# Conditioned softmax attention block followed by a linear-attention block, per row

A Trainium2 kernel in raw Bass, and a series of changes to it. Each change is traced through the code, then its result is given.

The first phase normalises each row of `x`, projects it to queries, keys and values from high and low float32r parts, and runs softmax attention in four groups of four heads; the second phase runs linear attention and conditioned output projections. In the first phase every group is a step of 16 slots, in which tensor interleaves exponent scores, score maxima for the next group, projection quarters and transposes of the next row. Projections and transposes share two PSUM banks, `work_bank`: `uses_of` numbers the uses in slot order, tensor raises `work_full` as uses finish, and `take_bank` for number n waits until `work_read` is at least n − 1. Scalar computes the exponentials and high parts, vector the maxima, low parts and biases, pool adds probabilities, and sync moves the stacked queries, keys and shift rows by DMA. All order between engines comes from counted semaphores.

## The inputs

The reference program's inputs, by name, type and shape:

~~~text
x: float32 [16, 512, 512]
cond_2048: float32 [16, 1024]
mask_BxS_ff1: float32 [16, 512]
mask_BxSx1_fk1: float32 [16, 512, 1]
L0_cond_norm_w: float32 [512]
L0_cond_norm_b: float32 [512]
L0_cond_q_w: float32 [512, 512]
L0_cond_q_b: float32 [512]
L0_cond_k_w: float32 [512, 512]
L0_cond_k_b: float32 [512]
L0_cond_v_w: float32 [512, 512]
L0_cond_v_b: float32 [512]
L0_cond_emb_w: float32 [1024, 1024]
L0_cond_emb_b: float32 [1024]
L0_cond_sb_norm_w: float32 [512]
L0_cond_sb_norm_b: float32 [512]
L0_cond_out_w: float32 [512, 512]
L0_cond_out_b: float32 [512]
L1_cond_ln_w: float32 [512]
L1_cond_ln_b: float32 [512]
L1_cond_Wq: float32 [512, 512]
L1_cond_bq: float32 [512]
L1_cond_Wk: float32 [512, 512]
L1_cond_bk: float32 [512]
L1_cond_Wv: float32 [512, 512]
L1_cond_bv: float32 [512]
L1_cond_W_emb: float32 [1024, 1024]
L1_cond_b_emb: float32 [1024]
L1_cond_ln2_w: float32 [512]
L1_cond_ln2_b: float32 [512]
L1_cond_W_out: float32 [512, 512]
L1_cond_b_out: float32 [512]
~~~

## The kernel

This version passes the check below. Parts that the changes do not touch are left out, as marked.

~~~python
from contextlib import ExitStack
import concourse.bass as bass
from concourse import mybir
F32 = mybir.dt.float32
F32R = mybir.dt.float32r
ALU = mybir.AluOpType
ACT = mybir.ActivationFunctionType
AXX = mybir.AxisListType.X
P = 128
T = 512
D = 512
TT = T // P
KT = D // P
DH0 = 32
HG = P // DH0
NG = KT
SLOTS = TT * HG
LAG = 3
H0 = NG * HG
DH1 = 64
H1 = D // DH1
TE = 1024
CT = TE // P
EPS = 1e-5
BIG = 1000000.0
DMA = 16
ROWS_MAX = 98
ROWS_EXP = 100
B_ROWS = 2 * (TE // P + 2 * KT) + 3 * KT
def by_head(features):
    return features.rearrange("p (j m) -> p m j", j=HG)
def as_by_head(features):
    return features.rearrange("p (m j) -> p m j", j=HG)
def high_of_weight(act, raw, row_scale, hi, hi_done, src=lambda w: w, dst=lambda w: w):
    for kt in range(KT):
        if row_scale is None:
            act.activation(dst(hi[:, kt, :]), src(raw[:, kt, :]), ACT.Copy).then_inc(hi_done, 1)
        else:
            act.activation(dst(hi[:, kt, :]), src(raw[:, kt, :]), ACT.Copy, scale=row_scale[:, kt:kt + 1]
                           ).then_inc(hi_done, 1)
def low_of_weight(dve, raw, row_scale, hi, lo, hi_done, lo_done, src=lambda w: w, dst=lambda w: w):
    for kt in range(KT):
        dve.wait_ge(hi_done, kt + 1)
        high = dst(hi[:, kt, :].bitcast(F32))
        if row_scale is None:
            last = dve.tensor_tensor(dst(lo[:, kt, :]), src(raw[:, kt, :]), high, ALU.subtract)
        else:
            last = dve.scalar_tensor_tensor(out=dst(lo[:, kt, :]), in0=src(raw[:, kt, :]),
                                            scalar=row_scale[:, kt:kt + 1], in1=high,
                                            op0=ALU.mult, op1=ALU.subtract)
    last.then_inc(lo_done, 1)
class Shared:
    def __init__(self, nc, ctx, B):
        def sb(name, shape):
            return ctx.enter_context(nc.sbuf_tensor(name, shape, F32))
        self.ident = sb("ident", [P, P])
        self.film_a = [sb(f"film_a{i}", [P, KT, B]) for i in range(2)]
        self.film_b = [sb(f"film_b{i}", [P, KT, B]) for i in range(2)]
        self.mask1_col = sb("mask1_col", [P, TT, B])
        self.cols = sb("b_cols", [P, B_ROWS])
        self.eb = [self.cols[:, 16 * i:16 * i + 8] for i in range(2)]
        self.n2w = [self.cols[:, 16 * i + 8:16 * i + 12] for i in range(2)]
        self.n2b = [self.cols[:, 16 * i + 12:16 * i + 16] for i in range(2)]
        self.lnw, self.lnb, self.k_b = (self.cols[:, 32 + 4 * i:36 + 4 * i] for i in range(3))
def attention_phase(nc, shared, x, mask, mask1, norm_w, norm_b, q_w, q_b, k_w, k_b, v_w, v_b, cond, films, b_vectors,
                    yT_dram, sums_dram, mb_dram, mb1_dram):
    B = x.shape[0]
    with ExitStack() as ctx:
        def sb(name, shape, dt=F32):
            return ctx.enter_context(nc.sbuf_tensor(name, shape, dt))
        def bank(name):
            return ctx.enter_context(nc.psum_tensor(name, [P, 512], F32))
        def sem(name):
            return ctx.enter_context(nc.semaphore(name))
        w_hi = {n: sb(f"w{n}_hi", [P, KT, D], F32R) for n in "qkv"}
        w_lo = {n: sb(f"w{n}_lo", [P, KT, D], F32R) for n in "qkv"}
        q_stack = sb("q_stack", [P, NG, HG, T], F32R)
        k_stack = sb("k_stack", [P, NG, HG, T], F32R)
        probs = sb("probs", [P, TT, HG, T])
        probs_sum = sb("probs_sum", [P, HG, T])
        xT_hi = sb("xT_hi", [P, KT, T], F32R)
        xT_lo = sb("xT_lo", [P, KT, T], F32R)
        v_sb = sb("v_sb", [P, TT, D])
        x_sb = sb("x_sb", [P, TT, D])
        stage = {n: sb(f"{n}_stage", [P, 2, T], F32R) for n in "qk"}
        y_stage = sb("y_stage", [P, 2, T])
        sums_stage = sb("sums_stage", [P, T])
        negmax = sb("negmax", [P, SLOTS])
        shift = sb("shift", [SLOTS, 2, P], F32R)
        ident = shared.ident
        head_sel = sb("head_sel", [P, NG, DH0])
        small_rows = sb("small_rows", [2 * KT, P])
        small_cols = sb("small_cols", [P, 2 * KT])
        nw, nb = (small_cols[:, KT * i:KT * (i + 1)] for i in range(2))
        bias_cols = sb("bias_cols", [P, 2, NG])
        bias = {n: bias_cols[:, i, :] for i, n in enumerate("qk")}
        v_bias = sb("v_bias", [P, D])
        mask_col = sb("mask_col", [P, TT, B])
        raw_bias = probs_sum[:, 0:2, :]
        full_bias = probs_sum[:, 2:4, :]
        emb = [[part.rearrange("p c n -> p (c n)").rearrange("p (c n) -> p c n", c=2)
                for part in (x_sb[:, :, :], probs[:, 0, :, :], probs[:, 1, :, :], last)]
               for last in (v_sb[:, :, :], probs[:, 2, :, :])]
        cond_rows = v_sb[0:B, 0:2, :].rearrange("p a n -> p (a n)")
        b_rows = v_sb[0:B_ROWS, 2, 0:P]
        ones = y_stage[0:2, 0, :]
        condT = sb("condT", [P, CT, DH0])
        row_sel = sb("row_sel", [P, B])
        film_rows = raw_bias
        film_c = sb("film_c", [P, 2, KT, B])
        w_raw = {n: probs[:, i, :, :] for i, n in enumerate("qkv")}
        mb_full = probs[0:B, 3, 0, :]
        mb1_full = y_stage[0:B, 1, :]
        mask_full = sums_stage[0:B, :]
        mb = probs[0:B, 3, 1:3, :]
        nb_rep = probs[:, 3, 3, :].rearrange("p (k c) -> p k c", k=KT)
        stats = sb("stats", [P, TT, 6])
        mv = sb("mv", [P, TT, 2])
        var_eps = sb("var_eps", [P, TT])
        rstd = sb("rstd", [P, TT])
        minus_half = sb("minus_half", [P, TT])
        max_bank = [bank(f"max_bank{i}") for i in range(2)]
        exp_bank = [bank(f"exp_bank{i}") for i in range(2)]
        y_bank = bank("y_bank")
        sums_bank = bank("sums_bank")
        work_bank = [bank(f"work_bank{i}") for i in range(2)]
        ident_zero, ident_done = sem("ident_zero"), sem("ident_done")
        norm_in, bias_in, mask_in = sem("norm_in"), sem("bias_in"), sem("mask_in")
        cond_in, b_rows_in, emb_in = sem("cond_in"), sem("b_rows_in"), sem("emb_in")
        cond_act, cond_turned, condT_done = sem("cond_act"), sem("cond_turned"), sem("condT_done")
        film_full, film_copied, row_sel_done = sem("film_full"), sem("film_copied"), sem("row_sel_done")
        film_made, film_step = sem("film_made"), sem("film_step")
        ones_set, ones_in, head_sel_zero = sem("ones_set"), sem("ones_in"), sem("head_sel_zero")
        w_in = {n: sem(f"w{n}_in") for n in "qkv"}
        cols_made, cols_done = sem("cols_made"), sem("cols_done")
        nb_rep_done = sem("nb_rep_done")
        w_hi_done, w_split = {n: sem(f"w{n}_hi_done") for n in "qkv"}, sem("w_split")
        bias_made, bias_full, v_bias_done = sem("bias_made"), sem("bias_full"), sem("v_bias_done")
        bias_turned, bias_done = sem("bias_turned"), sem("bias_done")
        mb_step, mb_stored = sem("mb_step"), sem("mb_stored")
        x_in, ln_stats = sem("x_in"), sem("ln_stats")
        rstd_done, xhat_done = sem("rstd_done"), sem("xhat_done")
        work_full, work_read = sem("work_full"), sem("work_read")
        hi_done = sem("hi_done")
        stack_in = [sem(f"stack_in{g}") for g in range(NG)]
        shift_hi, shift_in = sem("shift_hi"), [sem(f"shift_in{g}") for g in range(NG)]
        max_full, max_done = sem("max_full"), sem("max_done")
        exp_full, exp_done = sem("exp_full"), sem("exp_done")
        probs_added, pv_done = sem("probs_added"), sem("pv_done")
        v_done, v_added = sem("v_done"), sem("v_added")
        y_read, y_stored = sem("y_read"), [sem(f"y_stored{i}") for i in range(2)]
        sums_full, sums_read, sums_stored = sem("sums_full"), sem("sums_read"), sem("sums_stored")
        def projections(g, last):
            early, late = (8, 9, 10, 11), (13, 14, 15, 15)
            pair = [("q", "q", (g + 2) % NG, (0, 1, 2, 3)), ("k", "k", (g + 2) % NG, (4, 5, 6, 7))]
            if g == 0:
                return pair + [("v2", "v", 2, early), ("v3", "v", 3, late)]
            if g == 1:
                return pair
            if last:
                return []
            if g == 2:
                return pair + [("q1", "q", 1, late)]
            return [("k", "k", 1, (0, 1, 2, 3)), ("v0", "v", 0, (5, 7, 8, 9)), ("v1", "v", 1, late)]
        X_TURNS = (8, 9, 11, 13)
        MAX_TURN = 12
        def uses_of(g, last):
            at = [(slots[0], name) for name, _, _, slots in projections(g, last)]
            if g == 1 and not last:
                at += [(k, f"x{tt}") for tt, k in enumerate(X_TURNS)]
            if not last or g < NG - 1:
                at += [(MAX_TURN, "m")]
            return [name for _, name in sorted(at)]
        FIRST_USES = [f"x{tt}" for tt in range(TT)] + ["q0", "k0", "q1", "k1", "m", "v0", "v1"]
        USES = sum(len(uses_of(g, False)) for g in range(NG))
        assert USES % 2 == 0
        def maxima(k):
            return range(min(k * 3 // 2, SLOTS), min((k + 1) * 3 // 2, SLOTS))
        def exp_of(b, g, k):
            if k >= LAG:
                return b, g, k - LAG
            return (b, g - 1, k - LAG + SLOTS) if g else (b - 1, NG - 1, k - LAG + SLOTS)
        def use(b, g, what, last=False):
            n = len(FIRST_USES) + sum(len(uses_of(h, last)) for h in range(g)) + uses_of(g, last).index(what)
            return n, b * USES + n
        def step_of(b, g):
            return b * NG + g
        STACK_DMAS = 2 * 3 + 1
        order = {n: dict(src=by_head, dst=as_by_head) if n in "qk" else {} for n in "qkv"}
        def add_probs(eng, s, mt, first=False):
            eng.wait_ge(exp_done, SLOTS * s + HG * (mt + 1))
            if mt == 1:
                if not first:
                    eng.wait_ge(sums_full, s)
                so_far = probs[:, 0, :, :]
            else:
                eng.wait_ge(probs_added, (TT - 1) * s + mt - 1)
                so_far = probs_sum[:, :, :]
            eng.tensor_tensor(probs_sum[:, :, :], so_far, probs[:, mt, :, :], ALU.add
                               ).then_inc(probs_added, 1)
        block = ctx.enter_context(nc.Block())
        @block.sync
        def _(sp):
            sp.dma_start(x_sb[:, :, :], x[0].rearrange("(t p) d -> p t d", p=P)).then_inc(x_in, DMA)
            for i, src in enumerate((norm_w, norm_b)):
                sp.dma_start(small_rows[KT * i:KT * (i + 1), :], src.rearrange("(t p) -> t p", p=P)
                             ).then_inc(norm_in, DMA)
            def load_weight(n, w):
                sp.dma_start(w_raw[n], w.rearrange("(t p) n -> p t n", p=P)).then_inc(w_in[n], DMA)
            def load_emb(i, part):
                sp.dma_start(emb[i][part], films[i][part * 2 * P:(part + 1) * 2 * P, :]
                             .rearrange("(c p) n -> p c n", p=P)).then_inc(emb_in, DMA)
            load_weight("q", q_w)
            sp.dma_start(mask_full, mask).then_inc(mask_in, DMA)
            sp.dma_start(mb1_full, mask1).then_inc(mask_in, DMA)
            load_weight("k", k_w)
            sp.dma_start(cond_rows, cond).then_inc(cond_in, DMA)
            for dst, src in ((raw_bias[:, 0, :], q_b), (raw_bias[:, 1, :], k_b), (v_bias[:, :], v_b)):
                sp.dma_start(dst, src.partition_broadcast(P)).then_inc(bias_in, DMA)
            load_weight("v", v_w)
            at = 0
            for v in b_vectors:
                n = v.shape[0] // P
                sp.dma_start(b_rows[at:at + n, :], v.rearrange("(t p) -> t p", p=P)).then_inc(b_rows_in, DMA)
                at += n
            sp.wait_ge(mb_step, 6)
            sp.dma_start(mb_dram, mb).then_inc(mb_stored, DMA)
            sp.dma_start(mb1_dram, mb1_full).then_inc(mb_stored, DMA)
            sp.wait_ge(mb_stored, 2 * DMA)
            def mask_rows(b, g):
                sp.dma_start(k_stack[96:98, g, :, :].bitcast(F32),
                             mb_dram[b].unsqueeze(1).broadcast_to([2, HG, T])).then_inc(stack_in[g], DMA)
            def stack(n, g):
                parts = {"q": (0, 1, 0), "k": (0, 0, 1)}[n]
                dst = {"q": q_stack, "k": k_stack}[n]
                for row, part in enumerate(parts):
                    sp.dma_start(dst[DH0 * row:DH0 * row + DH0, g, :, :].bitcast(F32),
                                 stage[n][:, part, :].bitcast(F32)).then_inc(stack_in[g], DMA)
            def shift_rows(b, g, count):
                sp.wait_ge(work_read, count)
                for part in range(2):
                    sp.dma_start(q_stack[ROWS_MAX + part:ROWS_MAX + part + 1, g, :, :].bitcast(F32),
                                 shift[:, part, :].bitcast(F32)).then_inc(shift_in[g], DMA)
            sp.wait_ge(ones_set, 1)
            for rows in (q_stack[96:98, :, :, :], k_stack[98:100, :, :, :]):
                sp.dma_start(rows.bitcast(F32).rearrange("p g j t -> p (g j) t"),
                             ones.unsqueeze(1).broadcast_to([2, NG * HG, T])).then_inc(ones_in, DMA)
            mask_rows(0, 0)
            mask_rows(0, 1)
            sp.wait_ge(work_full, TT)
            load_emb(0, 0)
            for i in range(2):
                sp.wait_ge(w_split, i + 1)
                sp.wait_ge(bias_made, i + 1)
                load_emb(0, 1 + i)
            sp.wait_ge(cols_made, 3)
            load_emb(0, 3)
            for g in range(2):
                for i, n in enumerate("qk"):
                    sp.wait_ge(work_read, TT + 2 * g + i + 1)
                    stack(n, g)
            sp.wait_ge(film_full, 1)
            sp.wait_ge(w_split, 3)
            sp.wait_ge(bias_made, 3)
            for part in range(4):
                load_emb(1, part)
            shift_rows(0, 0, FIRST_USES.index("m") + 1)
            def step(b, g, last=False, first=False):
                def copied(name):
                    sp.wait_ge(work_read, use(b, g, name, last)[1] + 1)
                has_next = not last or g < NG - 2
                s_b, s_g = (b, g + 2) if g + 2 < NG else (b + 1, g + 2 - NG)
                if has_next:
                    if not (first and g + 2 < NG):
                        sp.wait_ge(exp_full, SLOTS * (step_of(b, g) - 1))
                    mask_rows(s_b, s_g)
                if g == 2 and not last:
                    sp.wait_ge(work_full, use(b, 1, f"x{TT - 1}")[1] + 1)
                    if not (type(b) is int and b + 2 >= B):
                        load_x(b + 2)
                if has_next and g < NG - 1:
                    copied("q")
                    stack("q", s_g)
                if not (first and g == 0):
                    store_y(b, g - 1) if g else store_y(b - 1, NG - 1)
                if has_next:
                    copied("k")
                    stack("k", s_g)
                if g == 0 and not first:
                    store_sums(b - 1)
                if not last or g < NG - 1:
                    n_b, n_g = (b, g + 1) if g + 1 < NG else (b + 1, 0)
                    shift_rows(n_b, n_g, use(b, g, "m", last)[1] + 1)
                if g == 2 and not last:
                    copied("q1")
                    stack("q", 1)
            def load_x(b):
                sp.dma_start(x_sb[:, :, :], x[b].rearrange("(t p) d -> p t d", p=P)).then_inc(x_in, DMA)
            def store_y(b, g):
                sp.wait_ge(y_read, step_of(b, g) + 1)
                sp.dma_start(yT_dram[b].rearrange("(j g l) t -> g j l t", j=HG, g=NG)[g], y_stage[:, g % 2, :]).then_inc(y_stored[g % 2], DMA)
            def store_sums(b):
                sp.wait_ge(sums_read, b + 1)
                for j in range(HG):
                    sp.dma_start(sums_dram[b][NG * j:NG * j + NG, :], sums_stage[DH0 * j:DH0 * j + NG, :]
                                 ).then_inc(sums_stored, DMA)
            sp.wait_ge(film_full, 2)
            load_x(1)
            for g in range(NG):
                step(0, g, first=True)
            with sp.Fori(1, B - 2) as b:
                for g in range(NG):
                    step(b, g)
            for g in range(NG):
                step(B - 2, g)
            for g in range(NG):
                step(B - 1, g, last=True)
            store_y(B - 1, NG - 1)
            store_sums(B - 1)
            for i in range(2):
                sp.wait_ge(y_stored[i], DMA * B * NG // 2)
            sp.wait_ge(sums_stored, DMA * HG * B)
        @block.gpsimd
        def _(pool):
            pool.memset(minus_half[:, :], -0.5).then_inc(ident_zero, 1)
            pool.memset(ident[:, :], 0.0).then_inc(ident_zero, 1)
            pool.wait_ge(ident_zero, 2)
            pool.affine_select(out=ident[:, :], in_=ident[:, :], compare_op=ALU.not_equal, fill=1.0,
                               base=0, pattern=[[-1, P]], channel_multiplier=1).then_inc(ident_done, 1)
            def inverse_deviation(b):
                pool.wait_ge(ln_stats, 3 * (b + 1))
                if not (type(b) is int and b == 0):
                    pool.wait_ge(xhat_done, TT * b)
                pool.tensor_tensor(rstd[:, :], var_eps[:, :], minus_half[:, :], ALU.pow).then_inc(rstd_done, 1)
            def step(b, g, first=False, last=False):
                s = step_of(b, g)
                if last and g == NG - 1:
                    return
                add_probs(pool, s, 1, first)
                add_probs(pool, s, 2)
                if g == 0 and not last:
                    inverse_deviation(b + 1)
                add_probs(pool, s, 3)
            inverse_deviation(0)
            for g in range(NG):
                step(0, g, first=(g == 0))
            with pool.Fori(1, B - 1) as b:
                for g in range(NG):
                    step(b, g)
            for g in range(NG):
                step(B - 1, g, last=True)
        @block.tensor
        def _(pe):
            def three_passes(out, lhs, rhs):
                n = 0
                for kt in range(KT):
                    for a, c in ((0, 0), (0, 1), (1, 0)):
                        last = pe.matmul(out, lhs(a, kt), rhs(c, kt), start=(n == 0), stop=(n == 3 * KT - 1))
                        n += 1
                return last
            wq_parts = {n: (w_hi[n], w_lo[n]) for n in "qkv"}
            xT = (xT_hi, xT_lo)
            def take_bank(n):
                static, number = n
                if static >= 2:
                    pe.wait_ge(work_read, number - 1)
                return work_bank[static % 2][:, :]
            def project_quarter(what, g, out, kt, first, stop):
                for i, (a, c) in enumerate(((0, 0), (0, 1), (1, 0))):
# ... lines 370 to 381 left out
            def max_scores(b, g, m, first=False):
# ... lines 383 to 385 left out
                if not (first and m < 2):
                    pe.wait_ge(max_done, SLOTS * step_of(b, g) + m - 1)
                pe.matmul(max_bank[m % 2][:, :], q_stack[0:ROWS_MAX, g, j, nt * P:(nt + 1) * P],
                          k_stack[0:ROWS_MAX, g, j, :], start=True, stop=True).then_inc(max_full, 1)
            def transpose_max(b, g, number):
                out = take_bank(number)
                pe.wait_ge(max_done, SLOTS * (step_of(b, g) + 1))
                pe.transpose(out[0:SLOTS, 0:P], negmax[:, :], ident[:, :]).then_inc(work_full, 1)
            def exp_scores(b, g, k, first=False):
                mt, j = k // HG, k % HG
                if k == 0:
                    pe.wait_ge(shift_in[g], 2 * DMA * (b + 1))
                if not (first and k < 2):
                    pe.wait_ge(exp_done, SLOTS * step_of(b, g) + k - 1)
                pe.matmul(exp_bank[k % 2][:, :], k_stack[0:ROWS_EXP, g, j, mt * P:(mt + 1) * P],
                          q_stack[0:ROWS_EXP, g, j, :], start=True, stop=True).then_inc(exp_full, 1)
            def weigh_values(b, g, mt):
                s = step_of(b, g)
                pe.wait_ge(exp_done, SLOTS * s + HG * (mt + 1))
                pe.wait_ge(v_done, TT * b + mt + 1)
                if mt == 0 and not (type(s) is int and s == 0):
# ... lines 407 to 412 left out
            def sum_probs(b, g):
                s = step_of(b, g)
                pe.wait_ge(probs_added, (TT - 1) * (s + 1))
                if type(s) is int and s == 0:
                    pe.wait_ge(film_step, 2)
# ... lines 418 to 481 left out
            pe.wait_ge(cols_done, 3)
            for m in range(SLOTS):
                max_scores(0, 0, m, first=True)
                if m == 2:
# ... lines 486 to 509 left out
            def step(b, g, last=False, first=False):
                banks = {}
                has_next = not last or g < NG - 1
                n_b, n_g = (b, g + 1) if g + 1 < NG else (b + 1, 0)
                for k in range(SLOTS):
                    if not (first and g == 0 and k < LAG):
                        exp_slot(*exp_of(b, g, k), first and g == 0)
                    if first and g == 0 and k == LAG:
                        film_columns(1)
                    if has_next:
                        for m in maxima(k)[:1]:
                            max_scores(n_b, n_g, m)
                        if k == MAX_TURN:
                            transpose_max(n_b, n_g, use(b, g, "m", last))
                    for name, what, tile, slots in projections(g, last):
                        for kt in range(KT):
# ... lines 526 to 531 left out
                            project_quarter(what, tile, banks[name], kt, kt == 0, kt == KT - 1)
                    if g == 1 and not last and k in X_TURNS:
                        tt = X_TURNS.index(k)
                        pe.wait_ge(xhat_done, TT * (b + 1) + tt + 1)
                        transpose_x(tt, use(b, 1, f"x{tt}"))
# ... lines 537 to 544 left out
            for g in range(NG):
                step(B - 1, g, last=True)
            for e in range(SLOTS - LAG, SLOTS):
                exp_slot(B - 1, NG - 1, e)
            weigh_values(B - 1, NG - 1, TT - 1)
            sum_probs(B - 1, NG - 1)
        @block.scalar
        def _(act):
# ... lines 553 to 567 left out
            def exp(b, g, k, first=False):
                mt, j = k // HG, k % HG
                s = step_of(b, g)
                act.wait_ge(exp_full, SLOTS * s + k + 1)
                if j == 0 and not first:
                    act.wait_ge(pv_done, TT * (s - 1) + mt + 1)
                    act.wait_ge(probs_added, (TT - 1) * (s - 1) + max(mt, 1))
                act.activation(probs[:, mt, j, :], exp_bank[k % 2][:, :], ACT.Exp).then_inc(exp_done, 1)
            def copy_y(b, g):
                s = step_of(b, g)
                act.wait_ge(pv_done, TT * (s + 1))
                if not (type(b) is int and b == 0 and g < 2):
# ... lines 580 to 620 left out
            def step(b, g, last=False, first=False):
                for k in range(SLOTS):
                    if not (first and g == 0 and k < LAG):
                        exp_slot(*exp_of(b, g, k), first and g == 0)
                    for name, what, tile, slots in projections(g, last):
                        if k == slots[-1] and what in "qk":
# ... lines 627 to 630 left out
                            high_of(what, tile, number, static)
                    if g == 1 and not last and k in X_TURNS:
                        tt = X_TURNS.index(k)
                        static, number = use(b, 1, f"x{tt}")
                        high_of_x(tt, number, static)
# ... lines 636 to 646 left out
            for g in range(NG):
                step(B - 1, g, last=True)
            for e in range(SLOTS - LAG, SLOTS):
                exp_slot(B - 1, NG - 1, e)
            copy_y(B - 1, NG - 1)
            copy_sums(B - 1)
        @block.vector
        def _(dve):
# ... lines 655 to 681 left out
            def add_value_bias(b, mt, static, number):
                dve.wait_ge(work_full, number + 1)
                if not (type(b) is int and b == 0):
                    dve.wait_ge(pv_done, TT * (step_of(b, 0) - 1) + mt + 1)
                dve.tensor_tensor(v_sb[:, mt, :], work_bank[static % 2][:, :], v_bias[:, :], ALU.add
                                  ).then_inc(work_read, 1)
            def maximum(b, g, m):
                dve.wait_ge(max_full, SLOTS * step_of(b, g) + m + 1)
                dve.tensor_reduce(negmax[:, m:m + 1], max_bank[m % 2][:, :], AXX, ALU.max, negate=True
                                  ).then_inc(max_done, 1)
            def split_shift(b, g, static, number):
                s = step_of(b, g)
                dve.wait_ge(work_full, number + 1)
                if not (type(s) is int and s == 0):
                    p_b, p_g = (b, g - 1) if g else (b - 1, NG - 1)
                    dve.wait_ge(shift_in[p_g], 2 * DMA * (p_b + 1))
                dve.tensor_copy(shift[:, 0, :], work_bank[static % 2][0:SLOTS, 0:P]).then_inc(shift_hi, 1)
                dve.wait_ge(shift_hi, s + 1)
                dve.tensor_tensor(shift[:, 1, :], work_bank[static % 2][0:SLOTS, 0:P],
                                  shift[:, 0, :].bitcast(F32), ALU.subtract).then_inc(work_read, 1)
            dve.memset(ones, 1.0).then_inc(ones_set, 1)
# ... lines 703 to 770 left out
            n -= 1
            for m in range(SLOTS):
                maximum(0, 0, m)
                if m == 6:
# ... lines 775 to 797 left out
            HIGHS = 2 * NG + TT
# ... lines 799 to 801 left out
            def step(b, g, last=False):
                has_next = not last or g < NG - 1
                n_b, n_g = (b, g + 1) if g + 1 < NG else (b + 1, 0)
                for k in range(SLOTS):
                    if has_next:
                        for m in maxima(k):
# ... lines 808 to 811 left out
                    if g == 1 and not last and 3 <= k < 3 + TT:
                        normalise_x(b + 1, [k - 3])
                    if g == 1 and not last and k - 1 in X_TURNS:
                        tt = X_TURNS.index(k - 1)
                        low_of_x(tt, use(b, 1, f"x{tt}")[0], high_count(b, 1, f"x{tt}"))
                    if k == 11 and (g == 0 or (g == NG - 1 and not last)):
                        mt = 2 if g == 0 else 0
                        add_value_bias(b if g == 0 else b + 1, mt, *use(b, g, f"v{mt}", last))
                    if has_next and k == MAX_TURN:
                        split_shift(n_b, n_g, *use(b, g, "m", last))
                    if g == 0 and not last and k == 13:
# ... lines 823 to 837 left out
            for mt in range(1, TT):
                add_probs(dve, step_of(B - 1, NG - 1), mt)
def projection_phase(nc, shared, x, out0_w, out0_b, q_w, q_b, k_w, v_w, v_b, out1_w, out1_b, yT_dram, sums_dram,
                     mb_dram, out):
    B = x.shape[0]
    SILUS = KT - 1
    with ExitStack() as ctx:
        def sb(name, shape, dt=F32):
            return ctx.enter_context(nc.sbuf_tensor(name, shape, dt))
        def sem(name):
            return ctx.enter_context(nc.semaphore(name))
        WEIGHTS = ("out0", "q", "k", "v", "out1")
# ... lines 850 to 853 left out
        def tiles(area, i):
            return area[:, i, :].rearrange("p (t n) -> p t n", t=TT)
# ... lines 856 to 884 left out
        RING = 6
        work_bank = [ctx.enter_context(nc.psum_tensor(f"b_work{i}", [P, 512], F32)) for i in range(RING)]
        sums_bank = ctx.enter_context(nc.psum_tensor("b_sums_bank", [P, 512], F32))
        att_bank = ctx.enter_context(nc.psum_tensor("b_att_bank", [P, 512], F32))
# ... lines 889 to 909 left out
        TILES = 4
        ORDER = tiles_of("KLAVMSH") + [("Q", 0), ("Q", 1)] + tiles_of("C") + [("Q", 2), ("Q", 3)] + tiles_of("XJY")
        FIRST = "ASCX"
        def order_of(kind):
            return [u for u in ORDER if not (kind == "first" and u[0] in "LM" or kind == "last" and u[0] in FIRST)]
        PER_ROW = len(ORDER)
        assert PER_ROW % RING == 0
        def use(kind, b, what, tile):
            if kind == "start":
                n = TILES * FIRST.index(what) + tile
                return n, n
            if kind == "end":
                n = len(order_of("last")) + TILES * "LM".index(what) + tile
            else:
                n = order_of(kind).index((what, tile))
            n += TILES * len(FIRST) - (0 if kind == "first" else TILES * 2)
            return n, PER_ROW * b + n
# ... lines 927 to 943 left out
        def _(sp):
            def load_y(b):
                sp.dma_start(yT_sb, yT_dram[b].rearrange("(g p) t -> p g t", p=P)).then_inc(y_in, DMA)
                sp.dma_start(sums_sb[:, :], sums_dram[b]).then_inc(y_in, DMA)
            def load_x(b, tt):
                sp.dma_start(x_sb[:, tt, :], x[b][tt * P:(tt + 1) * P, :]).then_inc(x_in[tt], DMA)
            def load_mask_bias(b):
                sp.dma_start(mask_bias[:, :], mb_dram[b].partition_broadcast(P)).then_inc(mask_bias_in, DMA)
            def load_weight(n, w):
                sp.dma_start(w_raw[n], w.rearrange("(t p) n -> p t n", p=P)).then_inc(w_in[n], DMA)
            load_y(0)
            load_weight("out0", out0_w)
            load_weight("k", k_w)
            for tt in range(TT):
                load_x(0, tt)
            for n, v in (("out0", out0_b), ("q", q_b), ("v", v_b), ("out1", out1_b)):
                sp.dma_start(rows[n][:, :], v.partition_broadcast(P)).then_inc(rows_in, DMA)
            load_mask_bias(0)
            load_weight("v", v_w)
            load_weight("q", q_w)
            load_weight("out1", out1_w)
            sp.wait_ge(work_full, use("start", 0, "A", TT - 1)[1] + 1)
            load_y(1)
            def iteration(kind, b, more=True):
                if kind != "last":
                    for g in range(NG):
                        wait_read(sp, kind, b, "K", g)
                    load_mask_bias(b + 1)
                    if more:
                        sp.wait_ge(work_full, use(kind, b, "A", TT - 1)[1] + 1)
                        load_y(b + 2)
                for tt in range(TT + 1):
                    if kind != "first" and tt < TT:
                        store(kind, b, b - 1, tt)
                    if kind != "last" and tt:
                        sp.wait_ge(hat_done["x1"], TT * b + tt)
                        sp.wait_ge(result_biased, TT * b + tt)
                        load_x(b + 1, tt - 1)
            def store(kind, b, row, tt):
                wait_read(sp, kind, b, "M", tt)
                sp.dma_start(out[row][tt * P:(tt + 1) * P, :], result[:, tt, :]).then_inc(stored[tt], DMA)
            iteration("first", 0)
            with sp.Fori(1, B - 2) as b:
                iteration("mid", b)
            iteration("mid", B - 2, more=False)
            iteration("last", B - 1)
            for tt in range(TT):
                store("end", B - 1, B - 1, tt)
            for tt in range(TT):
                sp.wait_ge(stored[tt], DMA * B)
# ... lines 994 to 1143 left out
        def _(act):
            def silus(kind, b, what, film, row, count, tiles=range(KT)):
                for kt in tiles:
                    u = use(kind, b, what, kt)
                    act.wait_ge(work_full, u[1] + 1)
                    if kt == 0 and kind != "start":
                        act.wait_ge(sT_lo_done, count)
                    if kt == KT - 1:
                        act.wait_ge(sT_lo_done, count + 1)
                    act.activation(silu[:, kt % SILUS, :], bank(u), ACT.Silu, scale=film_columns(film_a[film], kt, row),
                                   bias=film_columns(film_b[film], kt, row)).then_inc(bank_read[u[0] % RING], 1)
            def copies(kind, b, what, dst, last_reader):
                for i in range(4):
                    u = use(kind, b, what, i)
                    act.wait_ge(work_full, u[1] + 1)
                    act.activation(dst(i), bank(u), ACT.Copy
                                   ).then_inc(bank_read[u[0] % RING] if last_reader else x1T_hi_done, 1)
            def high_of_w(n):
                act.wait_ge(w_in[n], DMA)
                high_of_weight(act, w_raw[n], None if n in ("out0", "out1") else shared.lnw, w_hi[n], w_hi_done[n])
            high_of_w("out0")
            high_of_w("k")
            silus("start", 0, "S", 0, 0, 0)
            for n in ("v", "q", "out1"):
                high_of_w(n)
            copies("start", 0, "X", lambda i: x1T_hi[:, i, :], False)
            def iteration(kind, b):
                for g in range(NG):
                    if g == NG - 1 and kind != "first":
                        silus(kind, b, "L", 1, b - 1, KT * 2 * b, range(0, 2))
                    act.wait_ge(k_max_done, NG * b + g + 1)
                    act.activation(ekT[:, g, :], ekT[:, g, :], ACT.Exp, bias=kmax[:, g:g + 1],
                                   accum_out=ksum[:, g:g + 1]).then_inc(k_exp_done, 1)
                if kind != "first":
                    silus(kind, b, "L", 1, b - 1, KT * 2 * b, range(2, KT))
                for tt in range(TT):
                    wait_read(act, kind, b, "V", tt)
                    act.activation(v_sb[:, tt, :], v_sb[:, tt, :], ACT.Copy, scale=mask_col[:, tt, bass.ds(b, 1)]
                                   ).then_inc(v_done, 1)
                if kind != "last":
                    silus(kind, b, "S", 0, b + 1, KT * (2 * b + 1))
                copies(kind, b, "H", lambda i: ek[:, i, :], True)
                for tt in range(TT):
                    act.wait_ge(q_shifted, TT * b + tt + 1)
                    act.activation(q_sb[:, tt, :], q_sb[:, tt, :], ACT.Exp).then_inc(q_exp_done, 1)
                if kind != "last":
                    copies(kind, b, "X", lambda i: x1T_hi[:, i, :], False)
                copies(kind, b, "J", lambda i: eqT[:, i, :], True)
            iteration("first", 0)
            with act.Fori(1, B - 1) as b:
                iteration("mid", b)
            iteration("last", B - 1)
            silus("end", B - 1, "L", 1, B - 1, KT * (2 * B - 1))
        @block.gpsimd
        def _(pool):
            def inverse_deviation(n, row):
                pool.wait_ge(ln_step[n], 3 * (row + 1))
                pool.tensor_tensor(rstd[n][:, :], var_eps[n][:, :], minus_half[:, :], ALU.pow).then_inc(rstd_done[n], 1)
            def low_of_silu(count):
                for kt in range(KT):
                    pool.wait_ge(sT_hi_done, count + kt + 1)
                    pool.tensor_tensor(sT_lo[:, kt, :], silu[:, kt % SILUS, :], sT_hi[:, kt, :].bitcast(F32), ALU.subtract
                                       ).then_inc(sT_lo_done, 1)
            def bias_x(row):
                for tt in range(TT):
                    pool.wait_ge(x_in[tt], DMA * (row + 1))
                    pool.tensor_tensor(x_sb[:, tt, :], x_sb[:, tt, :], rows["out0"][:, :], ALU.add).then_inc(x_biased, 1)
            def bias_result(row, tiles):
                for tt in tiles:
                    pool.wait_ge(hat_done["x1"], TT * row + tt + 1)
                    if not (type(row) is int and row == 0):
                        pool.wait_ge(stored[tt], DMA * row)
                    pool.tensor_tensor(result[:, tt, :], x_sb[:, tt, :], rows["out1"][:, :], ALU.add
                                       ).then_inc(result_biased, 1)
            pool.memset(minus_half[:, :], -0.5).then_inc(const_set, 1)
            pool.wait_ge(const_set, 1)
            inverse_deviation("y0", 0)
            low_of_silu(0)
            pool.wait_ge(rows_in, 4 * DMA)
            bias_x(0)
            inverse_deviation("x1", 0)
            pool.wait_ge(bias_made, 3)
            pool.memset(att_bd[:, :, :], 0.0).then_inc(const_set, 1)
            def iteration(kind, b):
                if kind != "first":
                    inverse_deviation("y1", b - 1)
                    low_of_silu(KT * 2 * b)
                if kind != "last":
                    inverse_deviation("y0", b + 1)
                bias_result(b, range(0, 3))
                if kind != "last":
                    low_of_silu(KT * (2 * b + 1))
                bias_result(b, range(3, TT))
                if kind != "last":
                    bias_x(b + 1)
                for tt in range(TT):
                    if tt == 2 and kind != "last":
                        inverse_deviation("x1", b + 1)
                    pool.wait_ge(q_max_done, TT * b + tt + 1)
                    q = q_sb[:, tt, :].rearrange("p (h d) -> p h d", h=H1)
                    pool.tensor_tensor(q, q, qmax[:, tt, :].unsqueeze(2).broadcast_to([P, H1, DH1]), ALU.add
                                       ).then_inc(q_shifted, 1)
            iteration("first", 0)
            with pool.Fori(1, B - 1) as b:
                iteration("mid", b)
            iteration("last", B - 1)
            inverse_deviation("y1", B - 1)
            low_of_silu(KT * (2 * B - 1))
# ... lines 1252 to 1423 left out
_NAMES = ["x", "cond_2048", "mask_BxS_ff1", "mask_BxSx1_fk1", "L0_cond_norm_w", "L0_cond_norm_b", "L0_cond_q_w",
# ... lines 1425 to 1428 left out
def build(nc, i, out):
    B = i["x"].shape[0]
    yT_dram = nc.dram_tensor("yT_scratch", (B, D, T), F32, kind="Internal").ap()
    sums_dram = nc.dram_tensor("sums_scratch", (B, NG * HG, T), F32, kind="Internal").ap()
    mb0_dram = nc.dram_tensor("mask_bias0_scratch", (B, 2, T), F32, kind="Internal").ap()
    mb1_dram = nc.dram_tensor("mask_bias1_scratch", (B, T), F32, kind="Internal").ap()
# ... lines 1435 to 1447 left out
def kernel(**inputs):
# ... lines 1449 to 1453 left out
    for name in _NAMES:
        a = np.ascontiguousarray(inputs[name])
        arrays[f"in_{name}"] = a
        aps[name] = nc.dram_tensor(f"in_{name}", a.shape, mybir.dt.from_np(a.dtype), kind="ExternalInput").ap()
    out = nc.dram_tensor("out_x", arrays["in_x"].shape, F32, kind="ExternalOutput").ap()
# ... lines 1459 to 1462 left out
~~~

## The check

Each version is built for the chip and then run in the instruction-level simulator with its race detector on. The run must end, and the outputs must be finite and agree with the reference within bounds. A version can fail by a data race (a PSUM bank conflict among them), a semaphore race, a deadlock, NaN or inf, wrong values, a read of memory that it has not written, or a refusal by the build. The simulator fills memory that was never written with NaN and refuses most reads of bytes that still belong to an earlier tile.

## Change 1, to the kernel above

~~~diff
--- before.py
+++ after.py
@@ -161,7 +161,7 @@
                 return []
             if g == 2:
                 return pair + [("q1", "q", 1, late)]
-            return [("k", "k", 1, (0, 1, 2, 3)), ("v0", "v", 0, (5, 7, 8, 9)), ("v1", "v", 1, late)]
+            return [("k", "k", 1, (0, 2, 4, 6)), ("v0", "v", 0, early), ("v1", "v", 1, late)]
         X_TURNS = (8, 9, 11, 13)
         MAX_TURN = 12
         def uses_of(g, last):
@@ -292,6 +292,7 @@
                     n_b, n_g = (b, g + 1) if g + 1 < NG else (b + 1, 0)
                     shift_rows(n_b, n_g, use(b, g, "m", last)[1] + 1)
                 if g == 2 and not last:
+                    sp.wait_ge(exp_full, SLOTS * step_of(b, g))
                     copied("q1")
                     stack("q", 1)
             def load_x(b):
~~~

The change spreads group 3's "k" quarters over slots 0, 2, 4 and 6, moves "v0" to `early`, and adds an `exp_full` wait before `stack("q", 1)`. Two things are to be checked: whether `add_value_bias` at `k == 11` reads "v0" only after its last quarter has raised `work_full`, and whether the added wait's count is reached without a DMA sync issues afterwards.

Group 3's uses now start at slots 0, 8, 12 and 13, so `uses_of` still gives k 27, "v0" 28, "m" 29, "v1" 30 in row 0. Tensor finishes "k" in slot 6, before "v0" opens `work_bank[0]` in slot 8, so no two of them are accumulated at once. Scalar's high part of "k" follows its `slots[-1]`, now slot 6. "v0" ends in slot 11 and `transpose_max` follows in slot 12. The 29th `work_full` increment is therefore that of "v0", and `add_value_bias` at `k == 11` waits for exactly `number + 1` = 29. It reads a finished bank. "v1", number 30, waits for 29 reads, and vector's slot 11, whose `pv_done` wait is as before, needs only tensor slots up to 11, so that closes no circle.

The added wait asks for `exp_full` ≥ 32 in row 0. Group 1's last exponent score is issued in slot 2 of group 2. Sync has already passed `shift_rows`, which waited for vector's read of "m" from slot 12 of the same group. By the Trainium skill's page "TensorE: Matmul & The Clock Gate" matmuls complete in program order, so the count is met before sync asks and no following DMA matters.

Verdict: it passes the check.

Result: the version passed the check.

## Change 2, to the kernel above

~~~diff
--- before.py
+++ after.py
@@ -162,7 +162,7 @@
             if g == 2:
                 return pair + [("q1", "q", 1, late)]
             return [("k", "k", 1, (0, 1, 2, 3)), ("v0", "v", 0, (5, 7, 8, 9)), ("v1", "v", 1, late)]
-        X_TURNS = (8, 9, 11, 13)
+        X_TURNS = (8, 9, 10, 14)
         MAX_TURN = 12
         def uses_of(g, last):
             at = [(slots[0], name) for name, _, _, slots in projections(g, last)]
@@ -292,6 +292,7 @@
                     n_b, n_g = (b, g + 1) if g + 1 < NG else (b + 1, 0)
                     shift_rows(n_b, n_g, use(b, g, "m", last)[1] + 1)
                 if g == 2 and not last:
+                    sp.wait_ge(exp_full, SLOTS * step_of(b, g))
                     copied("q1")
                     stack("q", 1)
             def load_x(b):
~~~

The change sets `X_TURNS` to `(8, 9, 10, 14)` and makes sync wait on `exp_full` before `stack("q", 1)`. Two things are to be checked: whether vector can free x0's `work_bank` for x2 at slot 10 without needing later tensor work, and whether x3, behind "m" and now in slot 14, gets its `low_of_x` in group 1 and in the order `work_read` counts.

In row 0 `uses_of` numbers group 1 as q 16, k 17, x0 18, x1 19, x2 20, "m" 21, x3 22. x2 in slot 10 takes the bank of x0, so `take_bank` waits for 19 reads, the last being x0's `low_of_x` at vector's `k == 9`. Before it vector takes maxima up to 13 and 14, the pair that `maxima(9)` assigns to slot 9, and scalar's `high_of_x` for x0 belongs to slot 8. Nothing there needs tensor's slot 10.

"m" in slot 12 needs 20 reads, ending with x1 at `k == 10`. x3 in slot 14 needs 21, ending with x2 at `k == 11`. Vector then runs `split_shift` at 12 and x3's `low_of_x` at 15, still inside `range(SLOTS)`, so reads 22 and 23 come in the numbered order and group 2's q and k find their banks.

The added wait asks row 0 for `exp_full` ≥ 32, reached in slot 2 of group 2. Sync has by then waited in `shift_rows` for that group's "m" from slot 12, so the count is already present.

Verdict: it passes the check.

Result: the version passed the check.

## Change 3, on top of change 2

~~~diff
--- before.py
+++ after.py
@@ -162,7 +162,7 @@
             if g == 2:
                 return pair + [("q1", "q", 1, late)]
             return [("k", "k", 1, (0, 1, 2, 3)), ("v0", "v", 0, (5, 7, 8, 9)), ("v1", "v", 1, late)]
-        X_TURNS = (8, 9, 10, 14)
+        X_TURNS = (8, 10, 13, 15)
         MAX_TURN = 12
         def uses_of(g, last):
             at = [(slots[0], name) for name, _, _, slots in projections(g, last)]
~~~

The change sets `X_TURNS` to `(8, 10, 13, 15)`, keeping the `exp_full` wait before `stack("q", 1)`. Two things are to be checked: whether the `k - 1 in X_TURNS` test in vector's `step` reaches every x tile within `range(SLOTS)`, and whether "m" at slot 12 falls between x1 and x2 on every engine, as `uses_of` numbers them.

Vector's `step` loops `for k in range(SLOTS)` with `SLOTS` 16, and issues `low_of_x` when `k - 1 in X_TURNS`. For `(8, 10, 13, 15)` that means `k` 9, 11, 14 and 16. The last lies outside the range, so x3's low part is never issued, whereas slot 14 of the version it starts from gave 15.

In row 0 group 1 is numbered x0 18, x1 19, "m" 20, x2 21, x3 22. Tensor transposes "m" in slot 12 between x1 and x2, and vector's `split_shift` at 12 lies between 11 and 14. That order agrees, so after group 1 `work_read` holds 22, the reads of numbers 0 to 21.

Group 2's quarters use `xT_lo`, whose x3 part would come with read 23, and number 24 asks `take_bank` for 23 as well. Tensor waits for vector; vector's `maximum` waits for tensor's `max_full`; sync's `copied("q")` wants 24, and its `exp_full` wait lies behind that. Row 1 would lose one more: number 43 asks for 42 where only 41 reads can exist. Nothing releases the circle.

Verdict: it deadlocks.

Result: the version deadlocked.

~~~text
DeadlockException: Deadlock detected!
simulate(): machine quiescent with 19 timeline(s) still parked — deadlock:
  core 0 I-1199: parked on SemWait { wait: SyncWait { sync_type: semaphore, id: 141, ant_name: Some("work_read"), wait_mode: sem_ge_imm, wait_value: Some(23), wait_reg: None }, receive_overhead_ns: 12 }
  core 0 I-151: parked on SemWait { wait: SyncWait { sync_type: semaphore, id: 141, ant_name: Some("work_read"), wait_mode: sem_ge_imm, wait_value: Some(24), wait_reg: None }, receive_overhead_ns: 0 }
  core 0 I-2930: parked on SemWait { wait: SyncWait { sync_type: semaphore, id: 154, ant_name: Some("exp_full"), wait_mode: sem_ge_imm, wait_value: Some(31), wait_reg: None }, receive_overhead_ns: 8 }
[cut]
~~~

## Change 4, on top of change 2

~~~diff
--- before.py
+++ after.py
@@ -162,7 +162,7 @@
             if g == 2:
                 return pair + [("q1", "q", 1, late)]
             return [("k", "k", 1, (0, 1, 2, 3)), ("v0", "v", 0, (5, 7, 8, 9)), ("v1", "v", 1, late)]
-        X_TURNS = (8, 9, 10, 14)
+        X_TURNS = (8, 10, 11, 13)
         MAX_TURN = 12
         def uses_of(g, last):
             at = [(slots[0], name) for name, _, _, slots in projections(g, last)]
~~~

The change sets `X_TURNS` to `(8, 10, 11, 13)`, so x1 and x2 are transposed in adjacent slots just before "m". Two things are to be checked: whether vector at `k == 12` runs `low_of_x` for x2 and then `split_shift`, in the order `uses_of` numbers them, and whether every `take_bank` wait on `work_read` can be met by vector work that needs no later tensor instruction.

With `(8, 10, 11, 13)` row 0's group 1 is numbered q 16, k 17, x0 18, x1 19, x2 20, "m" 21, x3 22. In vector's slot 12, `k - 1` is 11, so x2's `low_of_x` is issued; `split_shift` for `k == MAX_TURN` is printed below it. The reads of 20 and 21 therefore follow the numbering, and tensor transposes x2 in slot 11 and "m" in slot 12.

For the banks, x1 in slot 10 needs 18 reads, ending with k, whose quarters end in slot 7. x2 in slot 11 needs 19, ending with x0 at vector slot 9. "m" in slot 12 needs 20, ending with x1 at vector slot 11, whose transpose is tensor's slot 10. x3 in slot 13 needs 21, ending with x2 at vector slot 12, which uses slot 11's transpose and runs before `split_shift`.

The last maximum belongs to slot 10, so vector's slots 11 and 12 wait for no further scores. x3's `low_of_x` falls at `k == 14`, inside the step, and supplies read 23. Every bank wait looks only backwards.

Verdict: it passes the check.

Result: the version passed the check.

## Change 5, to the kernel above

~~~diff
--- before.py
+++ after.py
@@ -163,7 +163,7 @@
                 return pair + [("q1", "q", 1, late)]
             return [("k", "k", 1, (0, 1, 2, 3)), ("v0", "v", 0, (5, 7, 8, 9)), ("v1", "v", 1, late)]
         X_TURNS = (8, 9, 11, 13)
-        MAX_TURN = 12
+        MAX_TURN = 11
         def uses_of(g, last):
             at = [(slots[0], name) for name, _, _, slots in projections(g, last)]
             if g == 1 and not last:
@@ -292,6 +292,7 @@
                     n_b, n_g = (b, g + 1) if g + 1 < NG else (b + 1, 0)
                     shift_rows(n_b, n_g, use(b, g, "m", last)[1] + 1)
                 if g == 2 and not last:
+                    sp.wait_ge(exp_full, SLOTS * step_of(b, g))
                     copied("q1")
                     stack("q", 1)
             def load_x(b):
~~~

The change lowers `MAX_TURN` from 12 to 11 and adds an `exp_full` wait before `stack("q", 1)`. Two things are to be checked: whether "m" and x2, sharing slot 11 in group 1, keep one order in `uses_of` and on every engine, and whether in group 0 the `work_full` count that `add_value_bias` awaits for "v2" implies that its last quarter is complete.

In group 1 "m" and x2 both start at slot 11, and `sorted(at)` compares the names next, so "m" is 20 and x2 21. Tensor's `step` prints `transpose_max` before the x transposes; vector runs `split_shift` at `k == 11` and x2's `low_of_x` at 12. One order holds there, and the `exp_full` wait follows group 2's "m", so its count is already met.

In group 0 "v2" starts at slot 8 and "m" at 11: q 11, k 12, "v2" 13, "m" 14. The quarters of "v2" are `early`, ending in slot 11. In that slot tensor issues `transpose_max` first and the projection loop after it, so the 14th `work_full` increment belongs to "m". Vector's `add_value_bias` for "v2" waits for `number + 1` = 14 and then reads `work_bank[1]`.

Nothing orders that read after the last quarter of "v2", still being accumulated into the same bank. The Trainium skill's page "PSUM — Partial Sum Buffer" states that two engines on one bank and quadrant at once collide, unarbitrated. This is a data race in row 0, and the sum can lack its last quarter.

Verdict: it fails with a data race.

Result: the version failed with a data race.

~~~text
PsumBankConflict: PSUM bank conflict (core 0): DVE READ(work_bank1) and the earlier PE WRITE(work_bank1) both use PSUM bank 7, partitions 0-31, and nothing orders them: the earlier instruction is PE instruction #257 and engine DVE is only synchronized with PE instructions through #254. Two engines may not access one 2048-byte PSUM bank within the same 32-partition quadrant at the same time, reads included and whether or not their bytes overlap (here partitions 0-127 on PE and 0-127 on DVE): the bank is one single-ported RAM per partition and the hardware does not arbitrate. On trn2 the NEFF runs to completion and NRT reports TRAINIUM_NC_ERROR_TYPE_PSUM_COLLISION (NRT_EXEC_COMPLETED_WITH_ERR, code 1004), a colliding read can return corrupted data and a colliding Activation or DVE write is mostly dropped; measured for every pairing of a PE write, an Activation read or write and a DVE read or write in one block, clean across quadrants and across banks. Order the two with a semaphore wait, or put them on different banks. (neuron-cc's scheduler fences such pairs, in a pass concourse does not run; Tile serializes the accesses to each PSUM bank.)
[cut]
~~~
